# A change to a kernel

A Trainium2 kernel in raw Bass. Each change is traced through the code before it is run; then its result is given, and at the end why.

## The kernel

This version passes the check below. Parts that the changes do not touch are left out, as marked.

~~~python
import concourse.bass as bass
from concourse import mybir
F32 = mybir.dt.float32
BF16 = mybir.dt.bfloat16
F32R = mybir.dt.float32r
U32 = mybir.dt.uint32
ALU = mybir.AluOpType
ACT = mybir.ActivationFunctionType
AX = mybir.AxisListType.X
P = 128
C = 256
CT = C // P
NB, T = 4, 256
TOK = NB * T
TT = TOK // P
HALF = 512
NH = TOK // HALF
# ... lines 18 to 24 stand in the diff
def tile(i, n=P):
    return slice(i * n, (i + 1) * n)
def flat(a):
    return a.rearrange("p a b -> p (a b)")
class Steps:
    def __init__(self, nc, name):
        self.sem, self.n = nc.alloc_semaphore(name), 0
# ... lines 32 to 34 left out
class Signal:
    def __init__(self, sem, base=0):
        self.sem, self.base, self.total = sem, base, base
    def up(self, n=1):
        self.total += n
        return self.sem
    def at(self, n):
        return self.sem, self.base + n
class Kernel:
    def __init__(self, nc, d, out):
        self.nc, self.d, self.out = nc, d, out
        self.base = (nc.sbuf_base + 63) // 64 * 64
        self.signals, self.spare, self.kept = {}, [], set()
        self.v_steps, self.a_steps = Steps(nc, "vector_steps"), Steps(nc, "scalar_steps")
        self.fences = nc.alloc_semaphore("stage_fence")
        self.pairs = [nc.alloc_psum_tensor(f"bank{i}", [P, 2, 512], F32) for i in range(4)]
        self.banks = [self.pairs[i // 2][:, i % 2, :] for i in range(8)]
        b = self.buf
        self.XT, self.XC = b("residual", [P, CT, TOK]), b("conditioned", [P, CT, TOK])
# ... lines 54 to 60 stand in the diff
        self.factors = [b(f"factor{i}", [P, CT, TOK]) for i in range(3)]
        self.low = self.base
        self.kv, self.kvg = b("side", [P, CT, TOK]), b("side_gain", [P, CT, TOK])
        self.ek, self.ekv = b("ek", [P, CT, TOK]), b("ekv", [P, CT, TOK])
        first = self.base
        self.m_cond = b("cond", [P, NB, d["cond"].shape[1]])
        self.at(first)
        self.euk_at = self.base
        self.euk = b("wkv_euk", [P, TOK])
        self.nf, self.df = b("wkv_nf", [P, TOK]), b("wkv_df", [P, TOK])
        self.backward_at = self.base
        self.nb = [b(f"wkv_nb{i}", [P, TOK]) for i in range(2)]
        self.db = [b(f"wkv_db{i}", [P, TOK]) for i in range(2)]
        self.high = self.base
    def buf(self, name, shape, dt=F32):
# ... lines 76 to 81 left out
    def at(self, base):
        self.base = base
# ... lines 84 to 96 left out
        at = self.d["vec_offsets"][name] + n
        return self.vecs[:, at:at + 1]
    def eps_col(self, v):
        return self.eps[:, EPS[v]:EPS[v] + 1]
    def v_tick(self):
        return self.v_steps.tick()
# ... lines 103 to 108 left out
def mm(e, out, pairs, start=True, stop=True):
    last = None
    for n, (lhs, rhs) in enumerate(pairs):
        last = e.matmul(out, lhs, rhs, start=start and n == 0, stop=stop and n == len(pairs) - 1, skip_group_check=True)
    return last
# ... lines 114 to 116 left out
def wkv_vector(k, e, jobs):
    for at, (l, ct) in enumerate(jobs):
# ... lines 119 to 124 left out
        for b in range(NB):
            dec = k.decay[:, l, ct, b:b + 1]
            now, later = slice(b * T, (b + 1) * T), slice(b * T + 1, (b + 1) * T)
            for x, before, behind in ((k.ekv, k.nf, nb), (k.ek, k.df, db)):
                xs = x[:, ct, now]
                e.tensor_tensor_scan(before[:, later], xs[:, 0:T - 1], dec.to_broadcast([P, T - 1]), 0.0, ALU.add, ALU.mult).then_inc(k.v_steps.sem, 1)
                k.v_tick()
                yield
                e.tensor_tensor_scan(behind[:, now][:, ::-1], dec.to_broadcast([P, T]), xs[:, ::-1], 0.0, ALU.mult, ALU.add).then_inc(k.v_steps.sem, 1)
# ... lines 134 to 199 left out
        e.tensor_tensor(k.XC[:, :, half(h)], k.XC[:, :, half(h)], k.factors[SLOT[l]][:, :, half(h)], ALU.mult).then_inc(k["conditioned"].up(), 1)
def conditioned(k, e, l, h):
    e.wait_ge(*k["conditioned"].at(2 * l + h + 1))
NORM_TILES = (2, 4, 4, 2, 2)
def norm_scalar(k, e, n, src, sq, rs, eps, first, each):
    signal, before = first
# ... lines 206 to 228 left out
def start_sync(k, e):
    d = k.d
    e.dma_start(k.vecs[:, :], d["vecs"]).then_inc(k["load_side"].up(16), 16)
    e.dma_start(k.m_cond[:, :, :], d["cond"].partition_broadcast(P)).then_inc(k["load_side"].up(16), 16)
    e.dma_start(k.kv[:, :, :], d["side"]).then_inc(k["load_side"].up(16), 16)
    e.dma_start(k.ident[:, :], d["ident"]).then_inc(k["load_x"].up(16), 16)
    e.dma_start(k.XT[:, :, :], d["x"]).then_inc(k["load_x"].up(16), 16)
def start_vector(k, e):
# ... lines 237 to 239 left out
    e.memset(k.ones[:, :], 1.0).then_inc(k["constants"].up(), 1)
    for v, n in EPS.items():
        e.memset(k.eps[:, n:n + 1], v).then_inc(k["constants"].up(), 1)
# ... lines 243 to 245 left out
    e.reduce_sum(k.tf[:, :], k.m_cond[:, :, :], AX).then_inc(k["time_sum"].up(), 1)
# ... lines 247 to 279 left out
class Linear:
    PAIRS = [(b, t, jj) for b in range(NB) for t in range(4) for jj in range(2)]
    NPR = 3
    def __init__(self, k):
# ... lines 284 to 292 left out
        low = k.base
# ... lines 294 to 302 left out
def linear_sync(k, e):
    m, d = k.linear, k.d
    e.dma_start(m.srow[:, :], d["l0_s"].partition_broadcast(P)).then_inc(k["load_l0_decay"].up(16), 16)
# ... lines 306 to 308 left out
def ternary_vector(k, e, w, part, total, n, loaded):
    wf = flat(w[:, :, :])
    e.wait_ge(*k[loaded].at(16))
    e.tensor_reduce(part[:, 0:1], wf, AX, ALU.add, apply_absolute_value=True).then_inc(k["ternary_part"].up(), 1)
# ... lines 313 to 315 left out
    e.reciprocal(part[:, 1:2], part[:, 0:1]).then_inc(k.v_steps.sem, 1)
    e.wait_ge(k.v_steps.sem, k.v_tick())
    e.tensor_scalar(wf, wf, part[:, 1:2], ROUND, ALU.mult, ALU.add).then_inc(k.v_steps.sem, 1)
    e.wait_ge(k.v_steps.sem, k.v_tick())
    e.tensor_scalar(wf, wf, -ROUND, -1.0, ALU.add, ALU.max).then_inc(k.v_steps.sem, 1)
    e.wait_ge(k.v_steps.sem, k.v_tick())
    e.tensor_scalar(wf, wf, 1.0, part[:, 0:1], ALU.min, ALU.mult).then_inc(k["ternary_ready"].up(), 1)
def linear_vector(k, e):
# ... lines 324 to 330 left out
    for n in range(0, 16, 2):
        dst, t, h, _ = m.projection(n)
        e.wait_ge(*k["l0_qk"].at(n + 1))
        e.tensor_copy(dst[:, t, half(h)], k.banks[n % 4][:, :]).then_inc(k["l0_qk_even"].up(), 1)
    e.wait_ge(*k["l0_zeroed"].at(1))
    for tt in range(TT):
# ... lines 337 to 355 left out
def linear_pool(k, e):
    m = k.linear
    e.memset(m.v[:, :, :], 0.0).then_inc(k["l0_zeroed"].up(), 1)
    for h in range(16):
        e.wait_ge(*k["l0_decays"].at(h + 1))
        for c, w in ((0, T), (T, P)):
            e.affine_select(out=m.decm[:, h, c:c + w], in_=m.decm[:, h, c:c + w], compare_op=ALU.is_ge, fill=0.0, base=0,
# ... lines 363 to 369 stand in the diff
    for h in range(16):
        e.activation(m.decm[:, h, :], m.dist[:, :], ACT.Exp, scale=m.srow[:, h:h + 1]).then_inc(k["l0_decays"].up(), 1)
    run_out(first)
    condition_scalar(k, e, 0)
    norm_scalar(k, e, 0, k.XC, m.sq, m.rs, 2.0 ** -23, (k["conditioned"], 0), 1)
    for n in range(1, 16, 2):
        dst, t, h, _ = m.projection(n)
        e.wait_ge(*k["l0_qk"].at(n + 1))
        e.copy(dst[:, t, half(h)], k.banks[n % 4][:, :]).then_inc(k["l0_qk_odd"].up(), 1)
    background = wkv_scalar(k, e, [(1, 0), (1, 1)])
    for n, (b, t, jj) in enumerate(m.PAIRS):
        if n >= 2 and (n - 2) % 2:
            pb, pt, _ = m.PAIRS[n - 2]
            e.wait_ge(*k["l0_mixed"].at(n - 1))
            e.mul(m.q4[:, pt, tile(pb, T)], k.banks[6 + ((n - 2) // 2) % 2][:, 0:T], 0.25).then_inc(k["l0_out"].up(), 1)
        step(background, 2)
    pb, pt, _ = m.PAIRS[31]
    e.wait_ge(*k["l0_mixed"].at(32))
    e.mul(m.q4[:, pt, tile(pb, T)], k.banks[7][:, 0:T], 0.25).then_inc(k["l0_out"].up(), 1)
    run_out(background)
    norm_scalar(k, e, 1, m.q4, m.k4, m.rs, 1e-6, (k["l0_out"], 0), 8)
# ... lines 391 to 397 stand in the diff
    norm_tensor(k, e, 0, m.sq)
    e.wait_ge(*k["ternary_ready"].at(2))
    for n in range(16):
        _, _, h, base = m.projection(n)
# ... lines 402 to 405 left out
        mm(e, banks[n % 4][:, :], [(m.wqkv[:, c, base:base + P], m.sq[:, c, half(h)]) for c in range(CT)]).then_inc(k["l0_qk"].up(), 1)
    for tt in range(TT):
# ... lines 408 to 413 left out
    for n in range(len(m.PAIRS) + 2):
# ... lines 415 to 426 left out
        if n >= 2:
# ... lines 428 to 433 left out
            for part in range(2):
                for i in range(2):
                    j, h = 32 * (2 * jj + i), 4 * t + 2 * jj + i
                    cols, src = (slice(P, T), slice(T, T + P)) if part else (slice(0, T), slice(0, T))
# ... lines 438 to 446 left out
def token_logits_tensor(k, e, l, w, n, done):
    for tt in range(TT):
# ... lines 449 to 452 left out
    last.then_inc(done.up(), 1)
def rows_tensor(k, e, src, n, done):
    for tt in range(TT):
        last = e.transpose(k.banks[6 + tt // 4][0:n, tile(tt % 4)], src[:, tt, :], k.ident[:, :])
        if tt % 4 == 3:
            last.then_inc(done.up(), 1)
def rows_vector(k, e, n, dst, done):
    for h in range(NH):
        e.wait_ge(*done.at(h + 1))
        e.tensor_copy(dst[0:n, half(h)], k.banks[6 + h][0:n, :]).then_inc(k.v_steps.sem, 1)
        last = k.v_tick()
    return last
def pick_top(k, e, scores, taken, hot, revi, tmp, n, after):
    def bc(a):
        return a.unsqueeze(2).to_broadcast([P, TT, n])
    mx, src = tmp[:, 0, :, 0], scores
    e.wait_ge(k.v_steps.sem, after)
    if taken is not None:
        src = tmp[:, 1, :, 0:n]
        e.scalar_tensor_tensor(src, taken, -BIG, scores, ALU.mult, ALU.add).then_inc(k.v_steps.sem, 1)
        e.wait_ge(k.v_steps.sem, k.v_tick())
    e.tensor_reduce(mx, src, AX, ALU.max).then_inc(k.v_steps.sem, 1)
    e.wait_ge(k.v_steps.sem, k.v_tick())
    e.tensor_tensor(hot, src, bc(mx), ALU.is_equal).then_inc(k.v_steps.sem, 1)
# ... lines 477 to 479 left out
    e.tensor_reduce(mx, hot, AX, ALU.max).then_inc(k.v_steps.sem, 1)
# ... lines 481 to 483 left out
class Top1:
    E, F = 8, 512
# ... lines 486 to 497 left out
        self.lg, self.hot, self.tmp = b("m0_lg", [P, TT, E]), b("m0_hot", [P, TT, E]), b("m0_tmp", [P, 2, TT, 16])
# ... lines 499 to 537 left out
    m, banks, E = k.top1, k.banks, k.top1.E
    st = k.v_steps.sem
# ... lines 540 to 577 left out
    e.tensor_scalar(m.row_at[:, :], m.expert[:, :], m.row(), None, ALU.add).then_inc(k["m0_rows"].up(), 1)
# ... lines 579 to 589 left out
    m, banks = k.top1, k.banks
# ... lines 591 to 626 left out
    m, banks = k.top1, k.banks
# ... lines 628 to 630 left out
    for tt in range(TT):
# ... lines 632 to 676 left out
    for tt in range(TT):
# ... lines 678 to 680 left out
        at = bass.IndirectOffsetOnAxis(ap=m.row_at[:, s:s + 1], axis=0)
# ... lines 682 to 689 left out
    for tt in range(TT):
        e.indirect_dma_start(m.back[:, tt, :], None, m.results, bass.IndirectOffsetOnAxis(ap=m.pos_at[:, tt:tt + 1], axis=0)).then_inc(k[f"m0_fetched{tt // 4}"].up(16), 16)
def top1_tensor(k, e):
    m, banks, F = k.top1, k.banks, k.top1.F
    e.wait_ge(*k["load_m0_router"].at(48))
    token_logits_tensor(k, e, 1, m.wr, m.E, k["m0_logits"])
    for tt in range(TT):
# ... lines 697 to 704 left out
    def shared(n, last):
# ... lines 706 to 715 left out
        if o >= last - 4:
            e.wait_ge(*k["m0_shared_product"].at(o + 1))
            for c in range(CT):
                done = mm(e, banks[c * NH + o % 2][:, :], [(m.sd[:, o // 2, tile(c)], m.s[o % 4][:, :])], start=o % 4 < 2, stop=o % 4 >= 2)
# ... lines 720 to 769 left out
class Banded:
    NG, Q = 16, 16
# ... lines 772 to 776 left out
    def __init__(self, k):
# ... lines 778 to 794 left out
        low = k.base
# ... lines 796 to 798 left out
        self.st = b("b_st", [P, 3, 4, 8])
        self.pt = [b(f"b_pt{i}", [P, 4, P]) for i in range(2)]
        self.qs = b("b_qs", [P, HALF])
        self.rows = k.nc.dram_tensor("b_values", [NB, 3 * self.Q + T, C], F32).ap()
# ... lines 803 to 833 left out
def banded_blocks(k, e, n, queries, done):
# ... lines 835 to 838 left out
    src = queries[:, tile(g)].rearrange("p (w q) -> p w q", q=m.Q).unsqueeze(2).to_broadcast([P, 8, 8, m.Q])
# ... lines 840 to 848 left out
    m, banks = k.banded, k.banks
    st = k.v_steps.sem
# ... lines 851 to 891 left out
def banded_keys(k, e, n, bank):
    m = k.banded
    kw = m.kw[n % 2][:, :, :].rearrange("p (b w) s -> p b w s", b=2)
    src = bank[:, :].rearrange("p (b w q) -> p b w q", b=2, q=m.Q)
# ... lines 896 to 908 left out
def banded_scalar(k, e):
    m, banks = k.banded, k.banks
# ... lines 911 to 920 left out
    for tt in range(TT):
# ... lines 922 to 924 left out
    for n in range(m.GROUPS + 2):
# ... lines 926 to 938 left out
        if o >= 0:
# ... lines 940 to 945 left out
            for i in range(4):
                rows = slice(32 * i, 32 * i + 32)
                dst = m.o4[rows, 2 * hh:2 * hh + 2, h * HALF + g * P:h * HALF + (g + 1) * P].rearrange("p a (w q) -> p w a q", q=m.Q)
# ... lines 949 to 971 left out
    m, banks = k.banded, k.banks
# ... lines 973 to 987 left out
    for tt in range(TT):
# ... lines 989 to 1057 left out
class Lora:
    E, F = 8, 896
    FT = F // P
    def __init__(self, k):
# ... lines 1062 to 1064 left out
        self.w1, self.w3, self.w2 = b("r_w1", [P, CT, F]), b("r_w3", [P, CT, F]), b("r_w2", [P, FT, C])
# ... lines 1066 to 1069 left out
        low = k.base
        self.revi, self.pr = b("r_revi", [P, TT, E]), b("r_pr", [P, TT, E])
        self.hot, self.tmp = b("r_hot", [P, TT, 18]), b("r_tmp", [P, 2, TT, 16])
        self.st = b("r_st", [P, 4, TT])
        k.at(low)
        after = k.base
# ... lines 1076 to 1101 left out
def lora_vector(k, e):
    m, banks, E = k.lora, k.banks, k.lora.E
# ... lines 1104 to 1107 left out
    pr, st, hot = m.pr[:, :, :], m.st, m.hot
# ... lines 1109 to 1140 left out
    for h in range(NH):
        background = wkv_vector(k, e, [(4 + h, 0), (4 + h, 1)])
        for c in range(CT):
# ... lines 1144 to 1146 left out
            for j in range(2):
                e.wait_ge(*k["r_low"].at(4 * h + 2 * c + j + 1))
                for i in range(2):
                    src = m.md[c][:, :] if i else m.maskx[:, 0, c, :]
                    e.tensor_tensor(m.am[i][j][:, c, :], src, banks[4 + j][:, :], ALU.mult).then_inc(k["r_low_masked"].up(), 1)
# ... lines 1152 to 1177 left out
def lora_scalar(k, e):
    m, banks = k.lora, k.banks
# ... lines 1180 to 1183 left out
    for h in range(NH):
# ... lines 1185 to 1187 left out
        for i in range(2):
            e.wait_ge(*k["r_spread"].at(6 * h + i + 1))
            e.copy(m.rwb[:, i, :], banks[i][:, :]).then_inc(k["r_spread_out"].up(), 1)
        for c in range(CT):
            for i in range(2):
                e.wait_ge(*k["r_spread"].at(6 * h + 2 + 2 * c + i + 1))
                e.copy(m.maskx[:, i, c, :], banks[2 + i][:, :]).then_inc(k["r_spread_out"].up(), 1)
# ... lines 1195 to 1206 left out
        at = {u: n for n, u in enumerate(m.order())}
# ... lines 1208 to 1212 left out
def lora_tensor(k, e):
    m, banks, FT = k.lora, k.banks, k.lora.FT
# ... lines 1215 to 1221 left out
    at = {u: n for n, u in enumerate(units)}
    for h in range(NH):
# ... lines 1224 to 1241 left out
        def low(ft, i):
# ... lines 1243 to 1246 left out
        for x, (ft, i) in enumerate(units):
# ... lines 1248 to 1259 left out
            if i == 1:
                low(ft, 0)
                if ft > 0:
                    low(ft - 1, 1)
        low(FT - 1, 1)
        e.wait_ge(*k["r_y_sum"].at(7 * h + 7))
        e.wait_ge(*k["r_low_sum"].at(2 * h + 2))
        for c in range(CT):
            mm(e, banks[4 + c][:, :], [(m.w2[:, ft, tile(c)], m.ys[:, ft, :]) for ft in range(FT)] +
               [(m.b2[:, x, tile(c)], m.u2[:, x, :]) for x in range(CT)]).then_inc(k["r_down"].up(), 1)
class Grouped:
    D, KV, R = 128, 4, 4
    SC = float(128) ** -0.5
    STEPS = 4 * NH
    UNITS = 8
    PASSES = STEPS + 2
    W = P + T
# ... lines 1277 to 1285 stand in the diff
        self.wo = b("g_wo", [P, R, C])
        self.rc, self.rsn, self.msk = b("g_rc", [P, T]), b("g_rsn", [P, T]), b("g_msk", [P, self.W])
        self.q, self.th = [b(f"g_q{i}", [P, R + 1, HALF]) for i in range(2)], [b(f"g_th{i}", [P, R, HALF]) for i in range(2)]
        self.v = [b(f"g_v{i}", [P, HALF]) for i in range(2)]
# ... lines 1290 to 1295 stand in the diff
    return a.unsqueeze(1).to_broadcast([a.shape[0], 2, T])
def grouped_sync(k, e):
    m, d = k.grouped, k.d
# ... lines 1299 to 1304 stand in the diff
            e.dma_start(m.wqk[:, :, :], d["g_qk"][g]).then_inc(k["load_g_qk"].up(16), 16)
        if g > 1:
            e.wait_ge(*k["g_down"].at(4 * g - 4))
        if g:
# ... lines 1309 to 1322 stand in the diff
    if s in (5, 7) and now is not None:
        return now, 0, (s - 5) // 2
# ... lines 1325 to 1329 left out
def grouped_centre(k, e, g):
    m, D = k.grouped, k.grouped.D
    heads = m.wqk[:, :, :].rearrange("p c (h d) -> p (c h) d", d=D)
    e.wait_ge(*k["load_g_qk"].at(16 * (g + 1)))
    e.reduce_sum(m.mean[:, :], heads, AX).then_inc(k.v_steps.sem, 1)
# ... lines 1335 to 1337 left out
    e.tensor_tensor(heads, heads, m.mean[:, :].unsqueeze(2).to_broadcast([P, CT * (m.R + 1), D]), ALU.subtract).then_inc(k["g_centred"].up(), 1)
# ... lines 1339 to 1364 left out
def grouped_inverse(k, e, a, u):
# ... lines 1366 to 1368 left out
    e.reciprocal(m.st[:, 2, c:c + 2], m.st[:, 1, c:c + 2]).then_inc(k["g_inverse"].up(), 1)
# ... lines 1370 to 1387 left out
def grouped_vector(k, e):
# ... lines 1389 to 1392 left out
    for n in range(m.PASSES):
        new, now, old = grouped_pieces(m, n)
        for s in range(m.UNITS):
# ... lines 1396 to 1428 left out
            if s == 7 and new is not None:
                grouped_rope(k, e, new, 0)
# ... lines 1431 to 1436 stand in the diff
    m = k.grouped
    e.wait_ge(*k["g_projected"].at(5 * f + j + 1))
    e.copy(m.q[f % 2][:, j, :], k.banks[(9 * f + j) % 2][:, :]).then_inc(k["g_copied"].up(), 1)
def grouped_square(k, e, f, j):
    m, n = k.grouped, 5 * f + j
# ... lines 1442 to 1445 left out
def grouped_variance(k, e, f, j):
    m, n = k.grouped, 5 * f + j
# ... lines 1448 to 1450 left out
    e.activation(m.rs[:, j, :], k.banks[2][:, :], ACT.Identity, scale=1.0 / m.D, bias=k.eps_col(1e-6)).then_inc(k["g_variance"].up(), 1)
def grouped_root(k, e, f, first, last):
    m = k.grouped
# ... lines 1454 to 1458 left out
def grouped_affine(k, e, f, j):
# ... lines 1460 to 1462 left out
    e.activation(r, r, ACT.Identity, scale=k.vcol(wn), bias=k.vcol(bn)).then_inc(k["g_affine"].up(), 1)
# ... lines 1464 to 1476 left out
def grouped_turned_out(k, e, a, b, j):
# ... lines 1478 to 1481 left out
    e.copy(m.pt[n % 2][:, :], k.banks[5][:, :]).then_inc(k["g_turned_out"].up(), 1)
# ... lines 1483 to 1560 left out
        at = (f % 2) * 4 + x
        last = mm(e, k.banks[7][:, tile(x)], [(k.XC[:, c, tile(at)], m.wgv[:, c, m.R * D:(m.R + 1) * D]) for c in range(CT)])
    last.then_inc(k["g_value"].up(), 1)
def grouped_sums(k, e, f, j):
# ... lines 1565 to 1568 left out
    mm(e, k.banks[2][:, :], [(k.ones[:, :], m.sq[n % 2][:, :])]).then_inc(k["g_sums"].up(), 1)
# ... lines 1570 to 1585 left out
        last = e.transpose(k.banks[5][:, tile(hd)], m.pp[4 * b + hd][:, tile(j)], k.ident[:, :])
# ... lines 1587 to 1632 left out
                grouped_sums(k, e, new, s - 1)
class Quantised:
# ... lines 1635 to 1651 stand in the diff
        self.hb, self.hqt = [b(f"q_hb{i}", [P, I], BF16) for i in range(2)], [b(f"q_hqt{i}", [P, IT, P], BF16) for i in range(2)]
# ... lines 1653 to 1686 stand in the diff
            o = k.XT[:, :, tile(tt)]
            e.wait_ge(*k["q_back"].at(tt + 1))
# ... lines 1689 to 1743 stand in the diff
            e.wait_ge(*k["q_xt"].at(tt + 1))
# ... lines 1745 to 1792 stand in the diff
                last = e.transpose(banks[4][:, tile(c)], k.XC[:, c, tile(tt)], k.ident[:, :])
# ... lines 1794 to 1825 stand in the diff
    NBU = 4
    JOBS = [(h, et, np) for h in range(NH) for et in range(4) for np in range(8)]
    def __init__(self, k):
        b, ET, N, EI = k.buf, self.ET, self.N, self.EI
        k.at(k.low)
# ... lines 1831 to 1839 left out
        low = k.base
        self.sq = b("s_sq", [P, CT, TOK])
        self.up = [[b(f"s_up{h}{et}", [P, 2, T + 3]) for et in range(ET)] for h in range(NH)]
# ... lines 1843 to 1853 left out
    up, n = m.up[h][et], 4 * (4 * h + et)
# ... lines 1855 to 1898 left out
def selective_vector(k, e):
    m, banks, N, ET = k.selective, k.banks, k.selective.N, k.selective.ET
# ... lines 1901 to 1903 left out
    for i in range(3):
        e.tensor_copy(m.pick3[2 * N * i:2 * N * (i + 1), :], k.ident[0:2 * N, 0:2 * N]).then_inc(k["s_picks"].up(), 1)
# ... lines 1906 to 1925 left out
    last = len(m.JOBS)
    for n in range(last + 1):
        if n < last:
# ... lines 1929 to 1931 left out
            e.tensor_tensor_scan(b, flat(k.pairs[n % 2][:, :, :]), b, 0.0, ALU.mult, ALU.add).then_inc(k["s_scanned"].up(), 1)
# ... lines 1933 to 1935 left out
        if n >= 1:
# ... lines 1937 to 1939 left out
            e.tensor_tensor(b, b, flat(k.pairs[2][:, :, :]), ALU.mult).then_inc(k["s_weighted"].up(), 1)
# ... lines 1941 to 1954 left out
    m, banks, ET = k.selective, k.banks, k.selective.ET
# ... lines 1956 to 1992 left out
    for n, (h, et, np) in enumerate(m.JOBS):
# ... lines 1994 to 2023 left out
    for n, (h, et, np) in enumerate(m.JOBS):
# ... lines 2025 to 2037 left out
def selective_tensor(k, e):
    m, banks, ET, N = k.selective, k.banks, k.selective.ET, k.selective.N
# ... lines 2040 to 2048 left out
        h, et, np = m.JOBS[n]
# ... lines 2050 to 2053 left out
    def low(h):
# ... lines 2055 to 2058 left out
    def raw(h):
# ... lines 2060 to 2083 left out
    last = len(m.JOBS)
# ... lines 2085 to 2129 left out
class Top4:
    E, I, K = 16, 176, 4
    Q = E * I // P
# ... lines 2133 to 2143 left out
        self.tmp, self.st, self.middle = b("e_tmp", [P, 2, TT, 16]), b("e_st", [P, TT]), b("e_middle", [E, TOK], BF16)
# ... lines 2145 to 2185 left out
    m, banks, E = k.top4, k.banks, k.top4.E
    pr, bi, hot, tk, st = m.pr[:, :, :], m.bi[:, :, :], m.hot[:, :, :], m.tk[:, :, :], m.st
# ... lines 2188 to 2268 left out
def top4_scalar(k, e):
    m, banks, E = k.top4, k.banks, k.top4.E
# ... lines 2271 to 2288 left out
    for n in range(m.UNITS + 1):
        x = n - 1 - m.SHARED
        if x >= 0:
# ... lines 2292 to 2294 left out
            e.copy(m.h[x % 4][0][:, :], m.s[(n - 1) % 4][:, :]).then_inc(k["e_hidden_high"].up(), 1)
# ... lines 2296 to 2316 left out
def top4_tensor(k, e):
    m, banks = k.top4, k.banks
# ... lines 2319 to 2329 left out
    for n in range(m.UNITS + 2):
# ... lines 2331 to 2349 left out
        if n == 3:
            e.wait_ge(*k["e_coefficients"].at(1))
            for tt in range(TT):
                turned = e.transpose(banks[2 + tt // 4][0:m.E, tile(tt % 4)], m.pr[:, tt, :], k.ident[:, :])
                if tt % 4 == 3:
                    turned.then_inc(k["e_rows_turned"].up(), 1)
# ... lines 2356 to 2375 left out
def build_program(nc, d, out):
    k = Kernel(nc, d, out)
    k.linear, k.top1, k.banded, k.lora = Linear(k), Top1(k), Banded(k), Lora(k)
    k.grouped = Grouped(k)
    k.quantised, k.selective, k.top4 = Quantised(k), Selective(k), Top4(k)
# ... lines 2381 to 2421 left out
    grouped_tensor(k, tensor)
    grouped_vector(k, vector)
# ... lines 2424 to 2429 stand in the diff
    meet(6)
    k.retire("q_")
# ... lines 2432 to 2447 left out
def _constants(np):
# ... lines 2449 to 2469 left out
    diag = np.where(j <= i, 0.0, -1e30).astype(np.float32)
# ... lines 2471 to 2480 left out
    inv = 1.0 / 1000000.0 ** (np.arange(0, 128, 2, dtype=np.float32) / 128)
# ... lines 2482 to 2490 left out
def _layout(inputs, np):
    a = {k: np.asarray(v) for k, v in inputs.items()}
    def km(wt):
        k, o = wt.shape
        return np.ascontiguousarray(wt.reshape(k // 128, 128, o).transpose(1, 0, 2))
# ... lines 2496 to 2503 left out
    blocks = [f"L{l}_{c}" for l in range(4) for c in ("cond", "cond2")]
# ... lines 2505 to 2518 left out
    ofs, at = {}, 0
# ... lines 2520 to 2534 left out
    for n, s in (("b_wq", "Wq"), ("b_wk", "Wk"), ("b_wv", "Wv"), ("b_wo", "Wo")):
        w = a["L1_attn_" + s].T
        r[n] = km(w)
# ... lines 2538 to 2540 left out
    r["b_global"] = km(a["L1_attn_global_tokens"][0].T)
    r["r_router"] = km(a["L1_ffn_Wg"].T)
    r["r_w1"], r["r_w3"], r["r_w2"] = km(a["L1_ffn_W1"].T), km(a["L1_ffn_W3"].T), km(a["L1_ffn_W2"].T)
    r["r_a1"], r["r_a3"] = km(a["L1_ffn_A1"].reshape(256, 256).T), km(a["L1_ffn_A3"].reshape(256, 256).T)
    r["r_a2"] = km(a["L1_ffn_A2"].reshape(256, 896).T)
    for n, s in (("r_b1", "B1"), ("r_b3", "B3"), ("r_b2", "B2")):
        w = a["L1_ffn_" + s]
        r[n] = km(w.transpose(0, 2, 1).reshape(256, w.shape[1]))
    wqkv = a["L2_attn_w_qkv"]
    wq, wg, wk, wv = wqkv[0:2048], wqkv[2048:4096], wqkv[4096:4608], wqkv[4608:5120]
    wq, wk = wq.reshape(16, 128, 256)[:, order], wk.reshape(4, 128, 256)[:, order]
    wg, wv = wg.reshape(16, 128, 256), wv.reshape(4, 128, 256)
# ... lines 2553 to 2560 stand in the diff
    r["s_alog"] = km(a["L3_attn_A_log"])
    r["s_wout"] = km(a["L3_attn_W_out"].T)
    r["e_router"] = km(np.concatenate([a["L3_ffn_rg_w"], a["L3_ffn_ru_w"]], 0).T)
# ... lines 2564 to 2568 left out
    r["e_shared_gu"] = km(np.concatenate([a["L3_ffn_Sg"], a["L3_ffn_Su"]], 0).T)
    sd = a["L3_ffn_Sd"].T
    r["e_shared_down"] = km(np.concatenate([sd, np.zeros((32, 256), np.float32)], 0))
# ... lines 2572 to 2587 left out
~~~

## The check

Each version is built for the chip and then run in the instruction-level simulator with its race detector on. The run must end, and the outputs must be finite and agree with the reference within bounds. A version can fail by a data race, a semaphore race, a deadlock, NaN or inf, wrong values, a read of memory that it has not written, or a refusal by the build. The simulator fills memory that was never written with NaN and refuses most reads of bytes that still belong to an earlier tile.

## Change 1, to the kernel above

~~~diff
--- before.py
+++ after.py
@@ -18,7 +18,7 @@
 NCOND = 8
 ROUND = 1.5 * 2.0 ** 23
 BIG = 1e30
-EPS = {2.0 ** -23: 0, 1e-6: 1, 1e-5: 2, 1.0: 3}
+EPS = {2.0 ** -23: 0, 1e-6: 1, 1e-5: 2, 1.0: 3, -ROUND: 4}
 SLOT = (0, 1, 0, 1, 0, 1, 2, 0)
 def half(h):
     return slice(h * HALF, (h + 1) * HALF)
@@ -54,7 +54,7 @@
         self.ident, self.identb = b("ident", [P, P]), b("identb", [P, P], BF16)
         self.ones = b("ones", [P, P])
         self.vecs = b("vecs", [P, d["vecs"].shape[1]])
-        self.eps = b("eps", [P, 4])
+        self.eps = b("eps", [P, 5])
         self.tf, self.gain = b("tf", [P, NB]), b("gain", [P, NB])
         self.decay = b("decay", [P, NCOND, CT, NB])
         self.factor_at = [self.base + i * 4 * CT * TOK for i in range(3)]
@@ -363,7 +363,7 @@
                             pattern=[[1, w]], channel_multiplier=-1).then_inc(k["l0_masks"].up(), 1)
 def linear_scalar(k, e):
     m = k.linear
-    e.wait_ge(*k["constants"].at(5))
+    e.wait_ge(*k["constants"].at(6))
     first = wkv_scalar(k, e, [(0, 0), (0, 1)])
     step(first, 1)
     e.wait_ge(*k["load_l0_decay"].at(32))
@@ -391,7 +391,7 @@
     norm_scalar(k, e, 2, m.q4, m.k4, m.rs, 2.0 ** -23, (k["normed"], 2), 1)
 def linear_tensor(k, e):
     m, banks = k.linear, k.banks
-    e.wait_ge(*k["constants"].at(5))
+    e.wait_ge(*k["constants"].at(6))
     for n, part in enumerate((m.partq, m.partp)):
         e.wait_ge(*k["ternary_part"].at(n + 1))
         mm(e, banks[7 - n][:, 0:1], [(k.ones[:, :], part[:, 0:1])]).then_inc(k["ternary_sum"].up(), 1)
@@ -1277,9 +1277,6 @@
     def __init__(self, k):
         b, D, R = k.buf, self.D, self.R
         k.at(k.high)
-        self.w1, self.w2 = b("q_w1", [P, 11, C]), b("q_w2", [P, CT, 704])
-        self.staged = k.base
-        k.at(k.high)
         self.wqk, self.wgv = b("g_wqk", [P, CT, (R + 1) * D]), b("g_wgv", [P, CT, (R + 1) * D])
         self.sq, self.turn = [b(f"g_sq{i}", [P, HALF]) for i in range(2)], [b(f"g_turn{i}", [P, HALF]) for i in range(2)]
         self.rs = b("g_rs", [P, R + 1, HALF])
@@ -1290,6 +1287,7 @@
         self.mean, self.st = b("g_mean", [P, CT * (R + 1)]), b("g_st", [P, 3, 2 * self.UNITS])
         self.pp = [b(f"g_p{i}", [P, self.W]) for i in range(self.UNITS)]
         self.pt = [b(f"g_pt{i}", [P, HALF]) for i in range(2)]
+        self.end = k.base
 def both(a):
     return a.rearrange("p (b t) -> p b t", b=2)
 def table(a):
@@ -1299,6 +1297,8 @@
     e.dma_start(m.wqk[:, :, :], d["g_qk"][0]).then_inc(k["load_g_qk"].up(16), 16)
     for a, name in ((m.rc, "rope_cos"), (m.rsn, "rope_sin"), (m.msk, "causal")):
         e.dma_start(a[:, :], d[name]).then_inc(k["load_g"].up(16), 16)
+    for i in range(2):
+        quantised_chunk(k, e, i)
     for g in range(m.KV):
         if g:
             e.wait_ge(*k["g_projected"].at(10 * g))
@@ -1309,14 +1309,21 @@
             e.dma_start(m.wo[:, :, :], d["g_wo"][g - 1]).then_inc(k["load_g_wo"].up(16), 16)
             e.wait_ge(*k["g_gate"].at(8 * g))
         e.dma_start(m.wgv[:, :, :], d["g_gv"][g]).then_inc(k["load_g_gv"].up(16), 16)
+        if g:
+            quantised_chunk(k, e, g + 1)
+    e.wait_ge(*k["q_scales"].at(1))
+    e.dma_start(k.quantised.kept.rearrange("s (o p) -> p s o", p=P), k.quantised.ws[:, :, :], allow_slow_non_contiguous=True).then_inc(k["q_scales_kept"].up(16), 16)
     e.wait_ge(*k["g_down"].at(4 * m.KV - 4))
     e.dma_start(m.wo[:, :, :], d["g_wo"][m.KV - 1]).then_inc(k["load_g_wo"].up(16), 16)
+    q = k.quantised
     e.wait_ge(*k["g_projected"].at(10 * m.KV))
     e.wait_ge(*k["g_gate"].at(8 * m.KV))
     e.wait_ge(*k["g_sums"].at(10 * m.KV))
-    e.dma_start(m.w1[:, :, :], d["q_w1"]).then_inc(k["load_q_up"].up(16), 16)
+    e.dma_start(q.w1f[:, :, :], d["q_w1"]).then_inc(k["load_q_w1"].up(16), 16)
     e.wait_ge(*k["g_roped"].at(10 * m.KV))
-    e.dma_start(m.w2[:, :, :], d["q_w2"]).then_inc(k["load_q_down"].up(16), 16)
+    e.wait_ge(*k["q_scales_kept"].at(16))
+    e.dma_start(q.inv[:, :], q.kept[1:2, :].partition_broadcast(P)).then_inc(k["load_q_w1"].up(16), 16)
+    e.dma_start(q.w2f[:, :, :], d["q_w2"]).then_inc(k["load_q_w2"].up(16), 16)
 def grouped_pieces(m, n):
     return (n if n < m.STEPS else None), (n - 1 if 0 < n <= m.STEPS else None), (n - 2 if n > 1 else None)
 def grouped_turn(s, new, now, old):
@@ -1431,6 +1438,12 @@
                 grouped_scale(k, e, new, 2)
             if s == 7 and now is not None:
                 grouped_inverse(k, e, now, 6)
+            if s == 5 and n in (0, 1, 3, 5, 6):
+                quantised_greatest(k, e, (0, 1, 3, 5, 6).index(n))
+            if n == m.PASSES - 2 and s == 7:
+                quantised_weights(k, e, 0)
+            if n == m.PASSES - 1 and s in (1, 4):
+                quantised_weights(k, e, (s + 2) // 3)
             if new is not None and s < 6:
                 step(background, 2)
 def grouped_copy(k, e, f, j):
@@ -1635,17 +1648,21 @@
     I = 704
     OT = 2 * 704 // P
     IT = 6
+    ROWS = OT + CT
     CHUNKS = [(0, 512), (512, 512), (1024, 2 * 704 - 1024)]
     def __init__(self, k):
-        k.at(k.grouped.staged)
-        b, I, IT = k.buf, self.I, self.IT
-        self.w1, self.w2 = k.grouped.w1, k.grouped.w2
+        b, I, IT, ROWS = k.buf, self.I, self.IT, self.ROWS
+        k.at(k.high)
+        self.w1f, self.inv, self.w2f = b("q_w1f", [P, CT, 2 * I]), b("q_inv", [P, ROWS * P]), b("q_w2f", [P, IT, C])
+        k.at(k.grouped.end)
+        self.ws = b("q_ws", [P, 2, ROWS])
+        low = k.base
+        self.raw = [b(f"q_raw{i}", [P, 4 * C]) for i in range(2)]
+        k.at(low)
         self.w1t, self.w2t = b("q_w1t", [P, CT, 2 * I], BF16), b("q_w2t", [P, IT, C], BF16)
-        self.s1b, self.s2b, self.st = b("q_s1b", [P, 2 * I]), b("q_s2b", [P, C]), b("q_st", [P, 4, 16])
-        low = k.base
-        self.wb = [b(f"q_wb{i}", [P, I], BF16) for i in range(2)]
-        self.wtmp, self.diag = b("q_tmp", [P, I]), b("q_diag", [P, P])
-        k.at(low)
+        self.kept = k.nc.dram_tensor("q_scales", [2, ROWS * P], F32).ap()
+        k.at(k.high)
+        self.sb, self.st = b("q_sb", [P, ROWS * P]), b("q_st", [P, 4, 16])
         self.xt, self.xb = [b(f"q_x{i}", [P, C]) for i in range(2)], [b(f"q_xb{i}", [P, C], BF16) for i in range(2)]
         self.xqt = [b(f"q_xqt{i}", [P, CT, P], BF16) for i in range(2)]
         self.tmp, self.g = [b(f"q_t{i}", [P, I]) for i in range(2)], [b(f"q_g{i}", [P, 2 * I]) for i in range(2)]
@@ -1653,34 +1670,59 @@
         self.ob = [b(f"q_ob{i}", [P, C]) for i in range(2)]
 def weight_blocks(n):
     return [(c, min(P, n - c * P)) for c in range((n + P - 1) // P)]
-def quantise(k, e, st, src, dst, tmp, c, after, done):
+def quantised_chunk(k, e, i):
+    m, d = k.quantised, k.d
+    if i >= 2:
+        e.wait_ge(*k["q_greatest"].at(i - 1))
+    if i < 3:
+        e.dma_start(m.raw[i % 2][:, :].rearrange("p (o c) -> p o c", c=C), d["q_rows1"][:, 4 * i:4 * i + 4, :]).then_inc(k[f"load_q_rows{i % 2}"].up(16), 16)
+    else:
+        e.dma_start(m.raw[i % 2][:, 0:m.I], d["q_rows2"][:, i - 3, :]).then_inc(k[f"load_q_rows{i % 2}"].up(16), 16)
+def quantised_greatest(k, e, i):
+    m = k.quantised
+    raw, ws = m.raw[i % 2], m.ws[:, :, :]
+    e.wait_ge(*k[f"load_q_rows{i % 2}"].at(16 * (i // 2 + 1)))
+    if i < 3:
+        n = min(4, m.OT - 4 * i)
+        dst, src = ws[:, 0, 4 * i:4 * i + n], raw[:, 0:n * C].rearrange("p (o c) -> p o c", c=C)
+    else:
+        dst, src = ws[:, 0, m.OT + i - 3:m.OT + i - 2], raw[:, 0:m.I]
+    e.tensor_reduce(dst, src, AX, ALU.max, apply_absolute_value=True).then_inc(k["q_greatest"].up(), 1)
+    if i == 4:
+        e.wait_ge(*k["q_greatest"].at(5))
+        e.tensor_scalar(ws[:, 0, :], ws[:, 0, :], 1.0 / 127.0, 1e-8, ALU.mult, ALU.max).then_inc(k.v_steps.sem, 1)
+        e.wait_ge(k.v_steps.sem, k.v_tick())
+        e.reciprocal(ws[:, 1, :], ws[:, 0, :]).then_inc(k["q_scales"].up(), 1)
+def quantised_weights(k, e, i):
+    m = k.quantised
+    e.wait_ge(*(k["load_q_w1"].at(32) if i < CT else k["load_q_w2"].at(16)))
+    if i < CT:
+        src, dst, inv = m.w1f[:, i, :], m.w1t[:, i, :], m.inv[:, 0:2 * m.I]
+    else:
+        src, dst, inv = m.w2f[:, :, :], m.w2t[:, :, :], m.inv[:, 2 * m.I:m.ROWS * P].unsqueeze(1).to_broadcast([P, m.IT, C])
+    e.tensor_tensor(src, src, inv, ALU.mult).then_inc(k.v_steps.sem, 1)
+    e.wait_ge(k.v_steps.sem, k.v_tick())
+    e.tensor_scalar(src, src, ROUND, ROUND + 127.0, ALU.add, ALU.min).then_inc(k.v_steps.sem, 1)
+    e.wait_ge(k.v_steps.sem, k.v_tick())
+    e.tensor_scalar(dst, src, ROUND - 127.0, -ROUND, ALU.max, ALU.add).then_inc(k["q_weights"].up(), 1)
+def quantised_sync(k, e):
+    m = k.quantised
+    e.dma_start(m.sb[:, :], m.kept[0:1, :].partition_broadcast(P)).then_inc(k["load_q_scales"].up(16), 16)
+def quantise(k, e, st, src, c, done):
     e.tensor_reduce(st[:, 0, c:c + 1], src, AX, ALU.max, apply_absolute_value=True).then_inc(k.v_steps.sem, 1)
     e.wait_ge(k.v_steps.sem, k.v_tick())
     e.tensor_scalar(st[:, 0, c:c + 1], st[:, 0, c:c + 1], 1.0 / 127.0, 1e-8, ALU.mult, ALU.max).then_inc(k.v_steps.sem, 1)
     e.wait_ge(k.v_steps.sem, k.v_tick())
     e.reciprocal(st[:, 1, c:c + 1], st[:, 0, c:c + 1]).then_inc(k.v_steps.sem, 1)
     e.wait_ge(k.v_steps.sem, k.v_tick())
-    e.tensor_scalar(tmp, src, st[:, 1, c:c + 1], ROUND, ALU.mult, ALU.add).then_inc(k.v_steps.sem, 1)
+    e.tensor_scalar(src, src, st[:, 1, c:c + 1], ROUND, ALU.mult, ALU.add).then_inc(k.v_steps.sem, 1)
     e.wait_ge(k.v_steps.sem, k.v_tick())
-    e.tensor_scalar(tmp, tmp, -ROUND, 127.0, ALU.add, ALU.min).then_inc(k.v_steps.sem, 1)
-    e.wait_ge(k.v_steps.sem, k.v_tick())
-    if after[1] > 0:
-        e.wait_ge(*after[0].at(after[1]))
-    e.tensor_scalar(dst, tmp, -127.0, None, ALU.max).then_inc(done.up(), 1)
+    e.tensor_scalar(src, src, ROUND + 127.0, ROUND - 127.0, ALU.min, ALU.max).then_inc(done.up(), 1)
 def quantised_vector(k, e):
     m, banks, I = k.quantised, k.banks, k.quantised.I
-    for o in range(m.OT + CT):
-        up = o < m.OT
-        src, n = (m.w1[:, o, :], C) if up else (m.w2[:, o - m.OT, :], I)
-        e.wait_ge(*(k["load_q_up"] if up else k["load_q_down"]).at(16))
-        quantise(k, e, m.st, src, m.wb[o % 2][:, 0:n], m.wtmp[:, 0:n], o, (k["q_turned"], o - 1), k["q_rounded"])
-        if o:
-            e.wait_ge(*k["q_scale"].at(o))
-        e.tensor_scalar(m.diag[:, :], k.ident[:, :], m.st[:, 0, o:o + 1], None, ALU.mult).then_inc(k["q_diag"].up(), 1)
-    e.wait_ge(*k["q_turned"].at(m.OT + CT))
-    e.wait_ge(*k["q_scale"].at(m.OT + CT))
-    for n in range(TT + 5):
-        tt = n - 5
+    e.wait_ge(*k["load_q_scales"].at(16))
+    for n in range(TT + 7):
+        tt = n - 7
         if 0 <= tt < TT:
             if tt == TT - 1:
                 arrive(k, e)
@@ -1689,55 +1731,42 @@
             e.tensor_tensor(o, o, banks[3][:, 0:C].rearrange("p (c t) -> p c t", c=CT), ALU.add).then_inc(k["q_added"].up(), 1)
             if tt % 4 == 3:
                 e.drain().then_inc(k["residual"].up(), 1)
-        tt = n - 1
+        tt = n - 6
         if 0 <= tt < TT:
-            i = tt % 2
-            e.wait_ge(*k["q_rows_out"].at(tt + 1))
-            quantise(k, e, m.st, m.xt[i][:, :], m.xb[i][:, :], m.xt[i][:, :], tt % 4, (k["q_xt"], tt - 1), k["q_rows_rounded"])
-        tt = n - 3
+            e.wait_ge(*k["q_down"].at(tt + 1))
+            if tt >= 2:
+                e.wait_ge(*k["q_back"].at(tt - 1))
+            e.scalar_tensor_tensor(m.ob[tt % 2][:, :], banks[7][:, 0:C], m.st[:, 0, 4 + tt % 4:5 + tt % 4], m.sb[:, 2 * I:m.ROWS * P],
+                                   ALU.mult, ALU.mult).then_inc(k["q_scaled"].up(), 1)
+        tt = n - 4
         if 0 <= tt < TT:
             i = tt % 2
             e.wait_ge(*k["q_silu"].at(tt + 1))
             e.tensor_tensor(m.tmp[i][:, :], m.tmp[i][:, :], m.g[i][:, I:2 * I], ALU.mult).then_inc(k.v_steps.sem, 1)
             e.wait_ge(k.v_steps.sem, k.v_tick())
-            quantise(k, e, m.st, m.tmp[i][:, :], m.hb[i][:, :], m.tmp[i][:, :], 4 + tt % 4, (k["q_ht"], tt - 1), k["q_hidden"])
-        tt = n - 2
+            quantise(k, e, m.st, m.tmp[i][:, :], 4 + tt % 4, k["q_hidden"])
+        tt = n - 3
         if 0 <= tt < TT:
             i = tt % 2
             for b, (c, w) in enumerate(m.CHUNKS):
                 e.wait_ge(*k["q_up"].at(3 * tt + b + 1))
-                e.scalar_tensor_tensor(m.g[i][:, c:c + w], banks[b][:, 0:w], m.st[:, 0, tt % 4:tt % 4 + 1], m.s1b[:, c:c + w], ALU.mult, ALU.mult).then_inc(k["q_up_out"].up(), 1)
-        tt = n - 4
+                e.scalar_tensor_tensor(m.g[i][:, c:c + w], banks[b][:, 0:w], m.st[:, 0, tt % 4:tt % 4 + 1], m.sb[:, c:c + w], ALU.mult, ALU.mult).then_inc(k["q_up_out"].up(), 1)
+        tt = n - 1
+        if 0 <= tt < TT:
+            e.wait_ge(*k["q_rows_out"].at(tt + 1))
+            quantise(k, e, m.st, m.xt[tt % 2][:, :], tt % 4, k["q_rows_rounded"])
+def quantised_scalar(k, e):
+    m, banks, I = k.quantised, k.banks, k.quantised.I
+    pb = [banks[5][:, :].bitcast(BF16), banks[6][:, :].bitcast(BF16)]
+    for n in range(TT + 6):
+        tt = n - 5
         if 0 <= tt < TT:
             i = tt % 2
-            e.wait_ge(*k["q_down"].at(tt + 1))
+            e.wait_ge(*k["q_ht"].at(tt + 1))
             if tt >= 2:
-                e.wait_ge(*k["q_back"].at(tt - 1))
-            e.scalar_tensor_tensor(m.ob[i][:, :], banks[7][:, 0:C], m.st[:, 0, 4 + tt % 4:5 + tt % 4], m.s2b[:, :], ALU.mult, ALU.mult).then_inc(k["q_scaled"].up(), 1)
-def quantised_scalar(k, e):
-    m, banks, I = k.quantised, k.banks, k.quantised.I
-    pb = [banks[6][:, :].bitcast(BF16), banks[7][:, :].bitcast(BF16)]
-    for o in range(m.OT + CT):
-        up = o < m.OT
-        e.wait_ge(*k["q_scale"].at(o + 1))
-        dst = m.s1b[:, tile(o)] if up else m.s2b[:, tile(o - m.OT)]
-        e.copy(dst, banks[0][:, 0:P]).then_inc(k["q_scale_out"].up(), 1)
-        e.wait_ge(*k["q_turned"].at(o + 1))
-        blocks = weight_blocks(C if up else I)
-        for c, w in blocks:
-            dst = m.w1t[:, c, tile(o)] if up else m.w2t[0:w, c, tile(o - m.OT)]
-            out = e.copy(dst, pb[o % 2][0:w, tile(c)])
-        out.then_inc(k["q_turned_out"].up(), 1)
-    pb = [banks[5][:, :].bitcast(BF16), banks[6][:, :].bitcast(BF16)]
-    e.wait_ge(*k["conditioned"].at(12))
-    for n in range(TT + 4):
-        tt = n
-        if 0 <= tt < TT:
-            i = tt % 2
-            e.wait_ge(*k["q_rows"].at(tt + 1))
-            if tt >= 2:
-                e.wait_ge(*k["q_rows_rounded"].at(tt - 1))
-            e.copy(m.xt[i][:, :], banks[4][:, 0:C]).then_inc(k["q_rows_out"].up(), 1)
+                e.wait_ge(*k["q_down"].at(tt - 1))
+            e.copy(flat(m.hqt[i][:, 0:m.IT - 1, :]), pb[1][:, 0:(m.IT - 1) * P]).then_inc(k["q_ht_out"].up(), 1)
+            e.copy(m.hqt[i][0:64, m.IT - 1, :], pb[1][0:64, (m.IT - 1) * P:m.IT * P]).then_inc(k["q_ht_out"].up(), 1)
         tt = n - 2
         if 0 <= tt < TT:
             i = tt % 2
@@ -1745,48 +1774,57 @@
             if tt >= 2:
                 e.wait_ge(*k["q_up"].at(3 * (tt - 2) + 3))
             e.copy(flat(m.xqt[i][:, :, :]), pb[0][:, 0:C]).then_inc(k["q_xt_out"].up(), 1)
+        tt = n
+        if 0 <= tt < TT:
+            e.wait_ge(*k["q_rows"].at(tt + 1))
+            if tt >= 2:
+                e.wait_ge(*k["q_rows_bytes"].at(tt - 1))
+            e.copy(m.xt[tt % 2][:, :], banks[4][:, 0:C]).then_inc(k["q_rows_out"].up(), 1)
+        tt = n - 4
+        if 0 <= tt < TT:
+            e.wait_ge(*k["q_hidden"].at(tt + 1))
+            if tt >= 2:
+                e.wait_ge(*k["q_ht"].at(tt - 1))
+            e.activation(m.hb[tt % 2][:, :], m.tmp[tt % 2][:, :], ACT.Identity, bias=k.eps_col(-ROUND)).then_inc(k["q_hidden_bytes"].up(), 1)
+        tt = n - 3
+        if 0 <= tt < TT:
+            i = tt % 2
             e.wait_ge(*k["q_up_out"].at(3 * tt + 2))
             if tt >= 2:
-                e.wait_ge(*k["q_hidden"].at(tt - 1))
+                e.wait_ge(*k["q_hidden_bytes"].at(tt - 1))
             e.activation(m.tmp[i][:, :], m.g[i][:, 0:I], ACT.Silu).then_inc(k["q_silu"].up(), 1)
-        tt = n - 4
+        tt = n - 1
         if 0 <= tt < TT:
-            i = tt % 2
-            e.wait_ge(*k["q_ht"].at(tt + 1))
+            e.wait_ge(*k["q_rows_rounded"].at(tt + 1))
             if tt >= 2:
-                e.wait_ge(*k["q_down"].at(tt - 1))
-            e.copy(flat(m.hqt[i][:, 0:m.IT - 1, :]), pb[1][:, 0:(m.IT - 1) * P]).then_inc(k["q_ht_out"].up(), 1)
-            e.copy(m.hqt[i][0:64, m.IT - 1, :], pb[1][0:64, (m.IT - 1) * P:m.IT * P]).then_inc(k["q_ht_out"].up(), 1)
+                e.wait_ge(*k["q_xt"].at(tt - 1))
+            e.activation(m.xb[tt % 2][:, :], m.xt[tt % 2][:, :], ACT.Identity, bias=k.eps_col(-ROUND)).then_inc(k["q_rows_bytes"].up(), 1)
 def quantised_tensor(k, e):
     m, banks, I = k.quantised, k.banks, k.quantised.I
-    pb = [banks[6][:, :].bitcast(BF16), banks[7][:, :].bitcast(BF16)]
-    for o in range(m.OT + CT):
-        e.wait_ge(*k["q_diag"].at(o + 1))
-        if o:
-            e.wait_ge(*k["q_scale_out"].at(o))
-        mm(e, banks[0][:, 0:P], [(k.ones[:, :], m.diag[:, :])]).then_inc(k["q_scale"].up(), 1)
-        e.wait_ge(*k["q_rounded"].at(o + 1))
-        if o >= 2:
-            e.wait_ge(*k["q_turned_out"].at(o - 1))
-        for c, w in weight_blocks(C if o < m.OT else I):
-            turned = e.transpose(pb[o % 2][0:w, tile(c)], m.wb[o % 2][:, c * P:c * P + w], k.identb[:, :])
-        turned.then_inc(k["q_turned"].up(), 1)
-    e.wait_ge(*k["conditioned"].at(12))
-    e.wait_ge(*k["q_scale_out"].at(m.OT + CT))
-    e.wait_ge(*k["q_turned_out"].at(m.OT + CT))
     pb = [banks[5][:, :].bitcast(BF16), banks[6][:, :].bitcast(BF16)]
-    for n in range(TT + 5):
-        tt = n - 5
+    for n in range(TT + 7):
+        tt = n - 6
         if 0 <= tt < TT:
-            i = tt % 2
             e.wait_ge(*k["q_scaled"].at(tt + 1))
             if tt:
                 e.wait_ge(*k["q_added"].at(tt))
             for c in range(CT):
-                last = e.transpose(banks[3][:, tile(c)], m.ob[i][:, tile(c)], k.ident[:, :])
+                last = e.transpose(banks[3][:, tile(c)], m.ob[tt % 2][:, tile(c)], k.ident[:, :])
             last.then_inc(k["q_back"].up(), 1)
+        tt = n - 5
+        if 0 <= tt < TT:
+            i = tt % 2
+            e.wait_ge(*k["q_hidden_bytes"].at(tt + 1))
+            if tt:
+                e.wait_ge(*k["q_ht_out"].at(2 * tt))
+            blocks = weight_blocks(I)
+            for c, w in blocks:
+                last = e.transpose(pb[1][0:w, tile(c)], m.hb[i][:, c * P:c * P + w], k.identb[:, :])
+            last.then_inc(k["q_ht"].up(), 1)
         tt = n
         if 0 <= tt < TT:
+            if tt % 4 == 0:
+                conditioned(k, e, 5, tt // 4)
             if tt:
                 e.wait_ge(*k["q_rows_out"].at(tt))
             for c in range(CT):
@@ -1794,32 +1832,29 @@
             last.then_inc(k["q_rows"].up(), 1)
         tt = n - 2
         if 0 <= tt < TT:
-            i = tt % 2
-            e.wait_ge(*k["q_rows_rounded"].at(tt + 1))
+            e.wait_ge(*k["q_rows_bytes"].at(tt + 1))
             if tt:
                 e.wait_ge(*k["q_xt_out"].at(tt))
             for c in range(CT):
-                last = e.transpose(pb[0][:, tile(c)], m.xb[i][:, tile(c)], k.identb[:, :])
+                last = e.transpose(pb[0][:, tile(c)], m.xb[tt % 2][:, tile(c)], k.identb[:, :])
             last.then_inc(k["q_xt"].up(), 1)
+        tt = n - 5
+        if 0 <= tt < TT:
+            e.wait_ge(*k["q_ht_out"].at(2 * tt + 2))
+            if tt == 0:
+                e.wait_ge(*k["q_weights"].at(3))
+            else:
+                e.wait_ge(*k["q_scaled"].at(tt))
+            mm(e, banks[7][:, 0:C], [(m.hqt[tt % 2][0:w, c, :], m.w2t[0:w, c, :]) for c, w in weight_blocks(I)]).then_inc(k["q_down"].up(), 1)
+        tt = n - 2
+        if 0 <= tt < TT:
             e.wait_ge(*k["q_xt_out"].at(tt + 1))
+            if tt == 0:
+                e.wait_ge(*k["q_weights"].at(2))
             for b, (c_, w) in enumerate(m.CHUNKS):
                 if tt:
                     e.wait_ge(*k["q_up_out"].at(3 * (tt - 1) + b + 1))
-                mm(e, banks[b][:, 0:w], [(m.xqt[i][:, c, :], m.w1t[:, c, c_:c_ + w]) for c in range(CT)]).then_inc(k["q_up"].up(), 1)
-        tt = n - 4
-        if 0 <= tt < TT:
-            i = tt % 2
-            e.wait_ge(*k["q_hidden"].at(tt + 1))
-            if tt:
-                e.wait_ge(*k["q_ht_out"].at(2 * tt))
-            blocks = weight_blocks(I)
-            for c, w in blocks:
-                last = e.transpose(pb[1][0:w, tile(c)], m.hb[i][:, c * P:c * P + w], k.identb[:, :])
-            last.then_inc(k["q_ht"].up(), 1)
-            e.wait_ge(*k["q_ht_out"].at(2 * tt + 2))
-            if tt:
-                e.wait_ge(*k["q_scaled"].at(tt))
-            mm(e, banks[7][:, 0:C], [(m.hqt[i][0:w, c, :], m.w2t[0:w, c, :]) for c, w in blocks]).then_inc(k["q_down"].up(), 1)
+                mm(e, banks[b][:, 0:w], [(m.xqt[tt % 2][:, c, :], m.w1t[:, c, c_:c_ + w]) for c in range(CT)]).then_inc(k["q_up"].up(), 1)
 class Selective:
     EI, N, ET = 512, 16, 4
     NP = 8
@@ -2424,6 +2459,7 @@
     grouped_scalar(k, scalar)
     meet(5)
     k.retire("g_")
+    quantised_sync(k, sync)
     quantised_tensor(k, tensor)
     quantised_vector(k, vector)
     quantised_scalar(k, scalar)
@@ -2553,8 +2589,11 @@
     r["g_qk"] = np.stack([km(np.concatenate([wq[4 * g:4 * g + 4].reshape(512, 256), wk[g]], 0).T) for g in range(4)])
     r["g_gv"] = np.stack([km(np.concatenate([wg[4 * g:4 * g + 4].reshape(512, 256), wv[g]], 0).T) for g in range(4)])
     r["g_wo"] = np.ascontiguousarray(a["L2_attn_w_o"].T.reshape(4, 4, 128, 256).transpose(0, 2, 1, 3))
-    r["q_w1"] = km(a["L2_ffn_w_gate_up"])
-    r["q_w2"] = km(a["L2_ffn_w_down"])
+    w1, w2 = a["L2_ffn_w_gate_up"], a["L2_ffn_w_down"]
+    r["q_rows1"] = km(np.concatenate([w1, np.zeros((128, 256), np.float32)], 0))
+    r["q_rows2"] = km(w2)
+    r["q_w1"] = km(w1.T)
+    r["q_w2"] = km(np.concatenate([w2.T, np.zeros((64, 256), np.float32)], 0))
     r["s_win"], r["s_wskip"] = km(a["L3_attn_W_in"].T), km(a["L3_attn_W_skip"].T)
     r["s_wd1"], r["s_wd2"] = km(a["L3_attn_Wd1"].T), km(a["L3_attn_Wd2"].T)
     r["s_wbc"] = km(np.concatenate([a["L3_attn_WB"], a["L3_attn_WC"]], 0).T)
~~~

### Trace

1. Hunks in order.
 - EPS gains `-ROUND: 4`, `eps` becomes [P, 5], and two `constants` waits go from 5 to 6.
 - Grouped drops w1/w2/staged and sets `self.end`.
 - `grouped_sync` issues five row chunks, stores scales to DRAM, then loads `w1f`, `inv`, `w2f`.
 - `grouped_vector` gains `quantised_greatest` and `quantised_weights`.
 - Quantised is laid out again at `k.high` and `grouped.end`; the weight loops on three engines go.
 - The token pipeline is restaged to depth 7, with rounding finished on ScalarE.
 - The build adds `quantised_sync`; the layout adds `q_rows1`, `q_rows2` and transposed weights.

2. Constants. Increments are one for `ones` and one per EPS entry, now 5, giving 6. Both printed waits use 6. ROUND is defined before EPS. `eps_col(-ROUND)` returns column 4, written by the memset of that loop. This closes.

3. Chunks. `q_rows1` is 1408+128=1536 rows, 12 blocks, so `4*i:4*i+4` for i=2 ends at 12. `ws` columns: i=0 gives 0:4, i=1 4:8, i=2 8:11 (n=3), i=3 column 11, i=4 column 12. ROWS=13, all written. Is a raw slot overwritten early? Chunk i waits `q_greatest` at i-1, which means reduction i-2 has finished. Slot 0 loads wait for 16, 32, 48, each issued only after the former one was consumed, so two DMAs in flight never share a count. The Trainium skill's DMA page warns of exactly that sharing; it does not arise here.

4. Scales. At i=4 the vector waits for 5, scales row 0, waits on `v_steps`, then the reciprocal raises `q_scales`. Sync waits on that before storing [P, 2, 13] into `kept`, viewed as p, s, o. Element o*128+p is output row o*128+p, matching `sb[:, c:c+w]` and the 2I:1664 tail. The read of `kept[1:2]` waits `q_scales_kept` at 16, full completion; `quantised_sync` reads it later on the same queue. No DRAM race.

5. Shape of `kept[1:2, :].partition_broadcast(P)`. For `cond` the same call on a 2-D tensor fills a 3-D `[P, NB, X]` target. By that pattern the new source may be [P, 1, 1664] against `inv[:, :]` [P, 1664]. Element counts and order agree, and the extra dim is of size one. Whether the builder refuses a size-one mismatch is not printed, so it remains a risk, not a fault.

6. Late loads over grouped buffers, offsets from `high`: wqk 0, wgv 5120, sq 10240, turn 14336, rs 18432 to 28672. `w1f` takes 0 to 11264, the same bytes as the old w1, with the same three waits. `inv` is 11264 to 17920 (sq, turn), after `g_sums` 40 and `g_roped` 40. `w2f` is 17920 to 24064 and newly covers rs rows 0 to 2. Does something read rs after the last rope? Names show variance, root, scale and affine feeding rope for each (f, j), and 40 ropes are all 5x8. That ordering supports the wait; the bodies are left out.

7. Can the sync queue stall the vector for ever? Chunk 2 follows `g_gate` 8 and `q_greatest` 1; it is consumed at n=3. Chunk 3 follows `g_gate` 16 and `g_down` 4; consumed at n=5. Chunk 4 follows `g_gate` 24, `g_projected` 30 and `g_down` 8; consumed at n=6, s=5. These concern f up to 5, f up to 5 and old f=3 (pass 5). If gates were issued as `now` late in pass 6 this would be tight; gate placement is left out. The last `wo` load waits `q_scales` from pass 6, and is wanted by the old piece of pass 8. `quantised_weights(0)` at n=8, s=7 needs all ropes; f=7 ropes start at n=7, s=7 with j=0. No cycle is visible.

8. Weights. `w1t` (5632 bytes) and `w2t` (3072) overlie raw (8192) after `ws`; the vector has waited for all five reductions, so raw is dead and every chunk has landed. `load_q_w1` is waited for at 32, the full total of two DMAs. Shapes: w1f [P, 2, 1408], w2f [P, 6, 256] with `inv` broadcast over 6; 704+64=768 rows. ROUND±127 is exact in fp32, and the result minus ROUND is an integer up to 127, exact in bf16.

9. Space. Grouped sums to 93,928 bytes; ws and the bf16 weights add 104+8704, giving 102,736. Below `high`: 16384+1280+20+32+256+24576+32768+28672=103,988 plus `vecs` and the starting base. The sum is 206,724 plus those two, against 208 KiB = 212,992. About 6.2 KB is left for them; vecs is a set of one-column vectors, so a fit is likely but not proved.

10. After `meet(5)`, `sb` overwrites w1f bytes. The fence separates them from the vector's reads; its body is left out. The new stage needs about 36 KB above `high`, well below `grouped.end`, so w1t and w2t survive.

11. Pipeline order, trip n=8. Tensor: back(2) needs scaled(2) of vector trip 8, which needs down(2) of trip 7. ht(3) needs hidden_bytes(3) from scalar trip 7. xt(6) needs rows_bytes(6), scalar trip 7. down(3) needs ht_out(3), first in scalar trip 8 and after ht(3). up(6) needs xt_out(6) after xt(6), and up_out(5) of vector trip 8. Scalar hidden_bytes(4) needs hidden(4), vector trip 8. No cycle. First trips: down(0) waits `q_weights` 3 and up(0) waits 2. Last: n=14 adds tile 7 after back(7) at n=13.

12. Slot reuse. xt is rewritten after rows_bytes(tt-2); xb after xt(tt-2); tmp after hidden_bytes(tt-2); hb after ht(tt-2); hqt after down(tt-2); ob after back(tt-2). g is rewritten by up_out(tt) at vector trip tt+3, after the multiply of tt-2 at trip tt+2, itself waited on. st column tt%4 is read at trip tt+3 and rewritten at tt+5; column 4+tt%4 at tt+6 and tt+8. Does the multiply read g's third chunk unwaited? `q_silu` covers two chunks only. The third comes from the same engine a trip earlier, with scaled and add instructions between. The VectorE page of the Trainium skill says one intervening DVE op removes the stale read, and scaled(5) lies between at n=11.

13. Banks. 0 to 2 are guarded by up_out, 3 by added, 4 by rows_out, 5 by xt_out, 6 by ht_out, 7 by scaled; each has one writer and one reader. The removed `conditioned` wait at 12 becomes 11 for tiles 0 to 3 and 12 for 4 to 7, matching the halves read. Scalar reaches XC only through bank 4, after tensor.

14. Weighing. No printed line gives a certain fault. The riskiest new access is `w2f` over rs, closed by `g_roped` at 40; the broadcast shape, space and gate placement carry the leftover doubt. The forecast is a pass.

Verdict before the run: it passes the check (chance of passing: 70 in 100).

### Result

The version failed with a data race.

~~~text
RaceCondition: Single-core race (core 0)
READ(q_g1_243) without proper synchronization with prior op WRITE(q_g1_243) which is DVE instruction #1594, but this READ is only synchronized with DVE instructions through #1593.
Prior Instruction I-8871 : DVE TensorScalarPtr wait:S[m0_rows]>=97 out=[dt.float32@q_g1_243_set+1024:[[1408, 128], [1, 384]]] in=[dt.float32@bank1_set:[[1024, 128], [1, 384]], dt.float32@q_st_233_set+3:[[64, 128], [1, 1]], dt.float32@q_sb_232_set+1024:[[1664, 128], [1, 384]]] op0=AluOpType.mult reverse0=False op1=AluOpType.mult reverse1=False apply_transpose=False is_tensor_scalar_addr=False is_scalar_tensor_tensor=True is_tensor_tensor_scan=False negate_second_output=False  update:S[m0_shared_gate]++1
Current Instruction I-8878 : DVE TensorTensor wait:S[g_turned_out]>=56 out=[dt.float32@q_t1_241_set:[[704, 128], [1, 704]]] in=[dt.float32@q_t1_241_set:[[704, 128], [1, 704]], dt.float32@q_g1_243_set+704:[[1408, 128], [1, 704]]] op=AluOpType.mult  update:S[vector_steps]++1
~~~

## Trying a fix

Step 12 found this gap and excused it. `q_g1_243` from 1024, 384 wide, is tile 7's third chunk, write #1594; `q_silu` covers only through #1593. Intervening scaled(5) is no wait. The multiply must itself wait for all three `q_up_out` increments.

~~~diff
--- before.py
+++ after.py
@@ -1743,4 +1743,5 @@
             i = tt % 2
             e.wait_ge(*k["q_silu"].at(tt + 1))
+            e.wait_ge(*k["q_up_out"].at(3 * tt + 3))
             e.tensor_tensor(m.tmp[i][:, :], m.tmp[i][:, :], m.g[i][:, I:2 * I], ALU.mult).then_inc(k.v_steps.sem, 1)
             e.wait_ge(k.v_steps.sem, k.v_tick())
~~~

The wait counts 3 * tt + 3 increments, so the third chunk is complete before the multiply reads it. VectorE issued all of those a trip earlier, and they depend on nothing after the multiply, so no deadlock arises. No count or buffer changes. What remains is a second fault in the last trips or in the values, which the race could have hidden; the other VectorE chains there already carry waits. Chance of passing: 88 in 100.

The patched version passed the check.

The run confirms that one wait lets the build and the whole check pass, steps 5 and 9's doubts included; a chip was not tried. It cures the fault: the multiply now counts the increment it lacked. Where other waits already ordered the pair it adds nothing new. It gives up no part of the change. A wait for `3 * tt + 3` in the Silu stage would also serve, but would hold Silu for a chunk it does not read.

## Why change 1 failed

The rule, which the check's message sets, is that a read must be synchronised with the completion of the earlier write, even on one engine. Before the change, `v_steps` waits in rows `quantise` gave that order, and at the tail the `q_back` wait, whose `q_scaled` followed the chunks. On a chip harm is unlikely: the add of tile 4 intervenes too, and the VectorE page measured one intervening DVE op removing stale reads.

The trace in hindsight. Step 12 asked the right question and closed it with a measurement on silicon about an intervening DVE op. The check includes a race detector, which asks for synchronisation with the write; that this measurement satisfies it was assumed. Tracing the waits tile by tile would have shown the gap: rows `quantise` stops at tile 7, so its `v_steps` waits end with trip n=8; trip n=10 has the drain, which likely covers tile 6; trip n=11 has neither. Step 12 took n=11 as its example and saw that `q_silu` covers two chunks only, but let an instruction in between stand in for the missing wait. Step 14 then ranked `w2f` over rs as riskiest and found no certain fault; the patched version passes with that overlay unchanged. The recounted figures 93,928, 103,988 and 8,704 bytes hold as plain sums, before `buf` rounds each buffer up to 32 bytes.

To carry over. When a software pipeline's stages on one engine are reordered, check every same-engine write-then-read for a wait or a drain that covers the last write, and trace the tail trips, where stages that supplied that wait by accident drop out.
